# A change to a kernel

A Trainium2 kernel in Tile. Each change is traced through the code before it is run; then its result is given, and at the end why.

## The inputs

From the reference program:

~~~python
kernel_name = 'mk_sandwich_d1_jaxref_r4_050e3d'
_drawn_inputs = setup_inputs
def setup_inputs(seed: int=0):
    np.random.seed(seed)
    _w = jnp.asarray
    def _L0_attn_setup():
        import jax, jax.numpy as jnp
        import numpy as np
        H = 1024
        D = H // 4
        key = jax.random.key(seed)
        k1, k2, k3, k4, k5 = jax.random.split(key, 5)
        x = jax.random.normal(k1, (4, 1024, H), dtype=jnp.float32)
        s_in = 1.0 / np.sqrt(H)
        Wqkv = jax.random.normal(k2, (H, 3 * D), dtype=jnp.float32) * s_in
        bqkv = jax.random.normal(k3, (3 * D,), dtype=jnp.float32) * 0.01
        Wo = jax.random.normal(k4, (D, H), dtype=jnp.float32) * (1.0 / np.sqrt(D))
        bo = jax.random.normal(k5, (H,), dtype=jnp.float32) * 0.01
        return {'x': x, 'Wqkv': Wqkv, 'bqkv': bqkv, 'Wo': Wo, 'bo': bo}
    _L0_attn_in = _L0_attn_setup()
    def _L0_ffn_setup():
        import jax, jax.numpy as jnp
        import numpy as np
        D = 1024
        F = 2752
        B, S = (4, 512)
        key = jax.random.key(seed)
        k_x, k_g, k_u, k_d = jax.random.split(key, 4)
        scale = 0.02
        return {'x': jax.random.normal(k_x, (B, S, D), dtype=jnp.float32), 'W_gate': jax.random.normal(k_g, (F, D), dtype=jnp.float32) * scale, 'W_up': jax.random.normal(k_u, (F, D), dtype=jnp.float32) * scale, 'W_down': jax.random.normal(k_d, (D, F), dtype=jnp.float32) * scale}
    _L0_ffn_in = _L0_ffn_setup()
    _d = {'L0_attn_x': _L0_attn_in['x'], 'L0_attn_Wqkv': _L0_attn_in['Wqkv'], 'L0_attn_bqkv': _L0_attn_in['bqkv'], 'L0_attn_Wo': _L0_attn_in['Wo'], 'L0_attn_bo': _L0_attn_in['bo'], 'L0_ffn_W_gate': _L0_ffn_in['W_gate'], 'L0_ffn_W_up': _L0_ffn_in['W_up'], 'L0_ffn_W_down': _L0_ffn_in['W_down']}
    _x0 = _d['L0_attn_x']
    _d['L0_attn_x'] = jax.random.normal(jax.random.fold_in(jax.random.key(seed), 1), (1, 2048, 1024), dtype=_x0.dtype)
    del _x0
    return _d
def setup_inputs(seed=0):
    import zlib
    import numpy as np
    out = dict(_drawn_inputs(seed))
    spreads = {}
    factors = {}
    for name, (base, spread) in spreads.items():
        noise = np.random.default_rng([zlib.crc32(name.encode()), seed]).standard_normal(out[name].shape)
        drawn = base * np.exp(spread * noise) if base else spread * noise
        out[name] = jnp.asarray(drawn.astype(out[name].dtype))
    for name, factor in factors.items():
        out[name] = (out[name] * factor).astype(out[name].dtype)
    return out
~~~

## The kernel

This version passes the check below.

~~~python
from contextlib import ExitStack
import concourse.bass as bass
import concourse.tile as tile
from concourse import mybir
from concourse.masks import make_identity
from concourse._compat import with_exitstack
F32 = mybir.dt.float32
F32R = mybir.dt.float32r
AF = mybir.ActivationFunctionType
ALU = mybir.AluOpType
AX = mybir.AxisListType
PSUM = bass.MemoryType.PSUM
P = 128
T = 2048
C = 1024
D = 256
F = 2752
NT = T // P
NC_ = C // P
G = 512
NG = T // G
TB = G // P
FB = F // P
FR = F - FB * P
NKB = T // P
EPS = 1e-5
NPAIR = 10
HS = ("A11", "A12", "A22", "S1", "S2", "S3", "S4")
@with_exitstack
def block_kernel(ctx, tc, x, wqk, wv, bqk, bv, wo, bo, wgu, wlast, wd, out):
    nc = tc.nc
    def pool(name, side=None, **kw):
        return tc.alloc_tile_pool(name=name, bufs=1, side=side, reuse_waits="tile", **kw)
    def tl(p, shape, dt, name):
        return p.tile(shape, dt, tag=name, name=name, bufs=1)
    cpool = pool("const")
    ident = tl(cpool, [P, P], F32, "ident")
    make_identity(nc, ident)
    bqk_s = tl(cpool, [P, 4], F32, "bqk_s")
    bv_s = tl(cpool, [P, D], F32, "bv_s")
    bo_s = tl(cpool, [P, C], F32, "bo_s")
    mhalf = tl(cpool, [P, 16], F32, "mhalf")[:, 0:1]
    nc.vector.memset(mhalf, -0.5)
    ys = [tl(cpool, [P, 32], F32, f"ys{i}") for i in range(2 * TB)]
    NSM = 8
    small = [tl(cpool, [P, 32], F32, f"small{i}") for i in range(NSM)]
    small_n = [0]
    def small_tile():
        small_n[0] += 1
        return small[small_n[0] % NSM]
    bank_pool = pool("banks", space=PSUM)
    bank = [tl(bank_pool, [P, 512], F32, f"bank{i}") for i in range(8)]
    dram = ctx.enter_context(tc.tile_pool(name="dram", bufs=1, space=bass.MemoryType.DRAM))
    q_d = [tl(dram, [P, 2, G], F32, f"q_d{g}") for g in range(NG)]
    xT_d = [tl(dram, [C, G], F32, f"xT_d{g}") for g in range(NG)]
    at_d = [tl(dram, [P, C], F32, f"at_d{t}") for t in range(NT)]
    x1_d = [tl(dram, [P, C], F32, f"x1_d{t}") for t in range(NT)]
    hd = [[{n: tl(dram, [P, 512], F32, f"hd{s}_{p}_{n}") for n in HS} for p in range(NPAIR)] for s in range(2)]
    xs_d = [[tl(dram, [P, C], F32, f"xs_d{c}_{k}") for k in range(2)] for c in range(NC_ // 2)]
    td = [{n: tl(dram, [P, 512], F32, f"td{p}_{n}") for n in ("T1", "T2", "T3", "T4")} for p in range(NPAIR)]
    hr_d = [[tl(dram, [P, 512], F32, f"hr_d{s}_{k}") for k in range(2)] for s in range(2)]
    hl_d = [[tl(dram, [FR, 512], F32, f"hl_d{s}_{k}") for k in range(2)] for s in range(2)]
    a1 = tl(cpool, [P, 8, 2, 512], F32R, "a1")
    a2 = tl(cpool, [P, 8, 2, 512], F32R, "a2")
    f4 = [tl(cpool, [P, C], F32, f"f4_{i}") for i in range(5)]
    f2p = [tl(cpool, [P, C], F32, f"f2p{i}") for i in range(2)]
    f2 = [f2p[i // 2][:, (i % 2) * 512 : (i % 2) * 512 + 512] for i in range(4)] + [tl(cpool, [P, 512], F32, "f2_4")]
    rpool = pool("right", side="right")
    kx = tl(rpool, [P, 8, 2, 512], F32R, "kx")
    wvo = tl(rpool, [P, 4, 2, 512], F32R, "wvo")
    qa = tl(rpool, [P, 2, 2, 512], F32R, "qa")
    def slot(t, i):
        return t[:, i, :, :]
    def f32(ap):
        return ap.bitcast(F32)
    def split(hi, lo, src, lo_engine=None):
        nc.scalar.copy(hi, src)
        (lo_engine or nc.vector).tensor_tensor(lo, src, f32(hi), ALU.subtract)
    def norm_stats(halves, pin=None):
        s = small_tile()
        for i, h in enumerate(halves):
            b = nc.vector.bn_stats(s[:, 6 * i : 6 * i + 6], h)
            if pin:
                pin(b)
        nc.vector.bn_aggr(s[:, 12:14], s[:, 0:12])
        nc.vector.tensor_scalar(s[:, 14:15], s[:, 13:14], EPS, None, ALU.add)
        nc.gpsimd.tensor_tensor(s[:, 15:16], s[:, 14:15], mhalf, ALU.pow)
        return s[:, 12:13], s[:, 15:16], s
    def norm_rows(t, scalar):
        m, r, s = norm_stats([t[:, 0:512], t[:, 512:1024]])
        if scalar:
            nc.gpsimd.tensor_scalar(s[:, 16:17], m, r, -1.0, ALU.mult, ALU.mult)
            nc.scalar.activation(t, t, AF.Identity, bias=s[:, 16:17], scale=r)
        else:
            nc.vector.tensor_scalar(t, t, m, r, ALU.subtract, ALU.mult)
    def transpose_rows(t, dst, tb, banks):
        for hf in range(2):
            b = banks[hf]
            for j in range(4):
                cb = 4 * hf + j
                nc.tensor.transpose(b[:, j * P : (j + 1) * P], t[:, cb * P : (cb + 1) * P], ident)
            src = b.rearrange("p (j t) -> p j t", j=4)
            cols = slice(tb * P, (tb + 1) * P)
            split(dst[:, 4 * hf : 4 * hf + 4, 0, cols], dst[:, 4 * hf : 4 * hf + 4, 1, cols], src)
    def mm3(o, w, m, first, last):
        nc.tensor.matmul(o, w[0], m[0], start=first, stop=False)
        nc.tensor.matmul(o, w[0], m[1], start=False, stop=False)
        nc.tensor.matmul(o, w[1], m[0], start=False, stop=last)
    def kT(d, g):
        return slot(kx, 4 * d + g)
    vt = a1.rearrange("p a b c -> p (a b c)").rearrange("p (k h d) -> p k h d", h=2, d=D)
    xin, wraw, qst = f4[0:4], [f4[4], f2p[1]], f2[0:2]
    vst = [f2[4][:, 0:D], f2[4][:, D:]]
    wv_s = wvo.rearrange("p a b c -> p (a b c)").rearrange("p (k h d) -> p k h d", h=2, d=D)
    wqk_pool = pool("wqk", side="right")
    wqk_s = [tl(wqk_pool, [P, 8, 2, P], F32R, f"wqk{i}") for i in range(4)]
    x0_pool = pool("x0")
    xT = [tl(x0_pool, [P, 8, 2, G], F32R, "xT0"), a2]
    def load_x(t):
        nc.sync.dma_start(xin[t % TB], x[t * P : (t + 1) * P, :])
    raw_n = [0]
    WARM = 28
    def load_wqk(i):
        r = wraw[raw_n[0] % 2].rearrange("p (c f) -> p c f", f=P)
        raw_n[0] += 1
        nc.scalar.dma_start(r, wqk[i])
        split(wqk_s[i][:, :, 0, :], wqk_s[i][:, :, 1, :], r)
    def load_wv(i):
        r = wraw[raw_n[0] % 2].rearrange("p (c f) -> p c f", f=D)
        raw_n[0] += 1
        nc.scalar.dma_start(r, wv[:, 4 * i : 4 * i + 4, :])
        split(wv_s[:, 4 * i : 4 * i + 4, 0, :], wv_s[:, 4 * i : 4 * i + 4, 1, :], r)
    def prep1(t, banks):
        r = xin[t % TB]
        norm_rows(r, False)
        transpose_rows(r, xT[(t // TB) % 2], t % TB, banks)
        if t + TB < NT:
            load_x(t + TB)
    def qk(g, i, b):
        xg = xT[g % 2]
        for c in range(8):
            mm3(b, (wqk_s[i][:, c, 0, :], wqk_s[i][:, c, 1, :]), (xg[:, c, 0, :], xg[:, c, 1, :]), c == 0, c == 7)
        if i < 2 or g == 0:
            dst = kT(i, g) if i < 2 else qa[:, i - 2, :, :]
            nc.scalar.activation(dst[:, 0, :], b, AF.Identity, bias=bqk_s[:, i : i + 1])
            nc.vector.scalar_tensor_tensor(dst[:, 1, :], b, bqk_s[:, i : i + 1], f32(dst[:, 0, :]), ALU.add, ALU.subtract)
        else:
            s = qst[i % 2]
            nc.scalar.activation(s, b, AF.Identity, bias=bqk_s[:, i : i + 1])
            nc.sync.dma_start(q_d[g][:, i - 2, :], s)
    def v_block(g, tb, b):
        xg = xT[g % 2]
        cols = slice(tb * P, (tb + 1) * P)
        for c in range(8):
            nc.tensor.matmul(b, xg[:, c, 0, cols], wv_s[:, c, :, :].rearrange("p a f -> p (a f)"), start=(c == 0), stop=False)
            nc.tensor.matmul(b[:, D:], xg[:, c, 1, cols], wv_s[:, c, 0, :], start=False, stop=(c == 7))
        k = g * TB + tb
        s = vst[tb % 2]
        nc.vector.tensor_tensor(s, b[:, :D], bv_s, ALU.add)
        nc.vector.tensor_tensor(s, b[:, D:], s, ALU.add)
        split(vt[:, k, 0, :], vt[:, k, 1, :], s)
    for _ in range(WARM):
        nc.tensor.transpose(bank[5][:, 0:P], ident, ident)
    load_x(0)
    load_wv(0)
    load_x(1)
    load_wv(1)
    load_x(2)
    load_x(3)
    nc.scalar.dma_start(bv_s, bv.partition_broadcast(P))
    nc.scalar.dma_start(bqk_s, bqk)
    for tb in range(TB):
        prep1(tb, (bank[2 * (tb % 2)], bank[2 * (tb % 2) + 1]))
        load_wqk(tb)
        v_block(0, tb, bank[6 + tb % 2])
    nc.scalar.dma_start(bo_s, bo.partition_broadcast(P))
    qraw = f4[4].rearrange("p (d q) -> p d q", d=2)
    pair = [(f4[0], f4[1]), (f4[2], f4[3]), (f2p[0], f2p[1])]
    wo_s = wvo.rearrange("p a b c -> p (a b c)").rearrange("p (d h c) -> p d h c", d=2, h=2)
    pT = [a2[:, 4 * i : 4 * i + 4, :, :].rearrange("p a b c -> p (a b c)").rearrange("p (k h q) -> p k h q", h=2, q=P) for i in range(2)]
    o_s = [f2[4][:, 0:D], f2[4][:, D:]]
    EARLY = 2 * TB
    def q_load(g):
        nc.sync.dma_start(qraw, q_d[g])
        split(qs[g % 2][:, :, 0, :], qs[g % 2][:, :, 1, :], qraw)
    def scores(i, j):
        cols = slice((i % TB) * P, (i % TB + 1) * P)
        q = qs[(i // TB) % 2]
        for d in range(2):
            k = kT(d, j)
            mm3(bank[j], (q[:, d, 0, cols], q[:, d, 1, cols]), (k[:, 0, :], k[:, 1, :]), d == 0, d == 1)
        nc.vector.tensor_reduce(ys[i % 4][:, j : j + 1], bank[j], AX.X, ALU.max)
    def softmax(i):
        s = ys[i % 4]
        nc.vector.tensor_reduce(s[:, 4:5], s[:, 0:4], AX.X, ALU.max)
        nc.vector.tensor_scalar(s[:, 5:6], s[:, 4:5], -1.0 / 16.0, None, ALU.mult)
        for j in range(4):
            nc.scalar.activation(p_s[:, j * 512 : j * 512 + 512], bank[j], AF.Exp, bias=s[:, 5:6], scale=1.0 / 16.0, accum_out=s[:, 8 + j : 9 + j])
        nc.vector.tensor_reduce(s[:, 12:13], s[:, 8:12], AX.X, ALU.add)
        nc.vector.reciprocal(s[:, 13:14], s[:, 12:13])
    def turn(i, j):
        b = bank[(4, 7)[j % 2]]
        for n in range(4):
            k = 4 * j + n
            nc.tensor.transpose(b[:, n * P : (n + 1) * P], p_s[:, k * P : (k + 1) * P], ident)
        d = pT[i % 2][:, 4 * j : 4 * j + 4, :, :]
        split(d[:, :, 0, :], d[:, :, 1, :], b.rearrange("p (n q) -> p n q", n=4))
    def attend(i):
        b = bank[6]
        p = pT[i % 2]
        for k in range(NKB):
            nc.tensor.matmul(b, p[:, k, 0, :], vt[:, k, :, :].rearrange("p h d -> p (h d)"), start=(k == 0), stop=False)
            nc.tensor.matmul(b[:, D:], p[:, k, 1, :], vt[:, k, 0, :], start=False, stop=(k == NKB - 1))
        o = o_s[i % 2]
        nc.scalar.copy(o, b[:, :D])
        nc.vector.tensor_tensor(o, b[:, D:], o, ALU.add)
    def turn_o(i):
        b = bank[5][:, 0:D]
        for d in range(2):
            nc.tensor.transpose(b[:, d * P : (d + 1) * P], o_s[i % 2][:, d * P : (d + 1) * P], ident)
        split(oTs[i % 2][:, :, 0, :], oTs[i % 2][:, :, 1, :], b.rearrange("p (d q) -> p d q", d=2))
    def proj(i):
        a = pair[i % 3][0] if i < EARLY else f4[i % 2]
        oT = oTs[i % 2]
        for h, b in ((1, bank[5]), (0, bank[7])):
            cols = slice(h * 512, h * 512 + 512)
            for d in range(2):
                mm3(b, (oT[:, d, 0, :], oT[:, d, 1, :]), (wo_s[:, d, 0, cols], wo_s[:, d, 1, cols]), d == 0, d == 1)
            nc.vector.scalar_tensor_tensor(a[:, cols], b, ys[i % 4][:, 13:14], bo_s[:, cols], ALU.mult, ALU.add)
        if i >= EARLY:
            nc.sync.dma_start(at_d[i], a)
    def residual(t, a, xt):
        m, r, s = norm_stats([a[:, 0:512], a[:, 512:1024]], tc.keep_in_program_order if t >= EARLY else None)
        nc.gpsimd.tensor_scalar(s[:, 16:17], m, r, -1.0, ALU.mult, ALU.mult)
        nc.scalar.activation(a, a, AF.Identity, bias=s[:, 16:17], scale=r)
        (nc.gpsimd if t >= EARLY else nc.vector).tensor_tensor(xt, xt, a, ALU.add)
        nc.sync.dma_start(x1_d[t], xt)
        m, r, s = norm_stats([xt[:, 0:512], xt[:, 512:1024]])
        nc.gpsimd.tensor_scalar(s[:, 16:17], m, r, -1.0, ALU.mult, ALU.mult)
        nc.scalar.activation(a, xt, AF.Identity, bias=s[:, 16:17], scale=r)
    for g in range(NG):
        for i in range(4):
            qk(g, i, bank[4 + i % 2])
            if g + 1 < NG:
                prep1((g + 1) * TB + i, (bank[2 * (i % 2)], bank[2 * (i % 2) + 1]))
        if 0 < g < NG - 1:
            for tb in range(TB):
                v_block(g, tb, bank[6 + tb % 2])
    x0_pool.release()
    wqk_pool.release()
    wpool = pool("w")
    wr = [tl(wpool, [P, C], F32, f"wr{i}") for i in range(2)]
    qb = tl(wpool, [P, 2, 2, 512], F32R, "qb")
    spool = pool("s")
    p_s = tl(spool, [P, T], F32, "p_s")
    oTs = [tl(spool, [P, 2, 2, P], F32R, f"oTs{i}") for i in range(2)]
    xe = tl(spool, [P, C], F32, "xe")
    xpool = pool("xb", side="right")
    xb = tl(xpool, [P, 8, 2, 512], F32R, "xb")
    qs = [qa, qb]
    for j in range(4):
        scores(0, j)
    softmax(0)
    q_load(1)
    for tb in range(TB):
        v_block(NG - 1, tb, bank[6 + tb % 2])
    for d in range(2):
        nc.scalar.dma_start(f4[d], wo[d * P : (d + 1) * P, :])
        split(wo_s[:, d, 0, :], wo_s[:, d, 1, :], f4[d])
    def xpose(t, a, b, banks):
        for hf in range(2):
            o = banks[hf]
            for j in range(4):
                cb = 4 * hf + j
                nc.tensor.transpose(o[:, j * P : (j + 1) * P], a[:, cb * P : (cb + 1) * P], ident)
            s = b[:, hf * 512 : hf * 512 + 512]
            nc.scalar.copy(s, o)
            d = xT_d[t // TB][hf * 512 : hf * 512 + 512, (t % TB) * P : (t % TB + 1) * P]
            nc.sync.dma_start(d.rearrange("(j p) t -> p j t", p=P), s.rearrange("p (j t) -> p j t", j=4))
    def two(t):
        return t.rearrange("p (j n) -> p j n", j=2)
    def by_half(t):
        return t.rearrange("p (j c) h n -> p j c h n", j=2)
    def load_xq(r, g, cb):
        nc.sync.dma_start(two(r), xT_d[g].rearrange("(j c p) t -> c p j t", j=2, p=P)[cb])
    def split_xq(dst, cb, r):
        d = by_half(dst)
        split(d[:, :, cb, 0, :], d[:, :, cb, 1, :], two(r))
    q2 = [qa, qb]
    XQ = {"B11": (xb, 0), "B21": (xb, 4), "T1": (kx, 0), "T3": (kx, 4), "T4": (a1, 0), "B22": (a1, 4)}
    def xq(name, cb):
        if name == "T2":
            return q2[cb // 2][:, cb % 2, :, :]
        t, c = XQ[name]
        return t[:, c + cb, :, :]
    def split_x(name, cb, src):
        d = xq(name, cb)
        split(d[:, 0, :], d[:, 1, :], src)
    L, R = slice(0, 512), slice(512, 1024)
    def sum_x(r1, r2):
        add = lambda o, a, b, op: nc.vector.tensor_tensor(o, a, b, op)
        add(r2[:, R], r2[:, R], r2[:, L], ALU.subtract)
        add(r2[:, L], r2[:, L], r1[:, L], ALU.subtract)
        add(r1[:, L], r2[:, R], r1[:, L], ALU.add)
        add(r1[:, R], r1[:, R], r1[:, L], ALU.subtract)
    def build_x(g, cb, r1, r2):
        load_xq(r1, g, cb)
        load_xq(r2, g + 1, cb)
        split_xq(xb, cb, r1)
        split_x("B22", cb, r2[:, R])
        sum_x(r1, r2)
        split_x("T2", cb, r1[:, L])
        split_xq(kx, cb, r2)
        split_x("T4", cb, r1[:, R])
    pin = tc.keep_in_program_order
    def split_later(dst, src):
        pin(nc.scalar.copy(dst[:, :, 0, :], src))
        pin(nc.vector.tensor_tensor(dst[:, :, 1, :], src, f32(dst[:, :, 0, :]), ALU.subtract))
    def first_load(cb, r1, r2):
        load_xq(r1, 0, cb)
        load_xq(r2, 1, cb)
    def first_sums(cb, r1, r2):
        split_later(by_half(xb)[:, :, cb], two(r1))
        sum_x(r1, r2)
        nc.sync.dma_start(xs_d[cb][0], r1)
        nc.sync.dma_start(xs_d[cb][1], r2)
    class First:
        def __init__(self, dst, halves):
            self.dst, self.halves = dst, halves
        def load(self, r):
            self.r = r
            for h, d in zip((L, R), self.halves):
                nc.sync.dma_start(r[:, h], d)
        def use(self):
            split_later(self.dst, two(self.r))
    t13 = [First(by_half(kx)[:, :, cb], (xs_d[cb][1][:, L], xs_d[cb][1][:, R])) for cb in range(4)]
    t2 = [First(q2[n], (xs_d[2 * n][0][:, L], xs_d[2 * n + 1][0][:, L])) for n in range(2)]
    t4 = [First(by_half(a1)[:, :, cb], (xs_d[cb][0][:, R], xT_d[1][(4 + cb) * P : (5 + cb) * P, :])) for cb in range(4)]
    class Ring:
        def __init__(self, tiles):
            self.idle = list(tiles)
        def get(self):
            return self.idle.pop(0)
        def free(self, t):
            self.idle.append(t)
    flat = lambda t: t.rearrange("p a b c -> p (a b c)")
    slots = Ring([])
    raws = Ring([f4[4], f2p[0], f2p[1], wr[0]])
    raws2 = Ring([])
    class Feeder:
        def __init__(self):
            self.loads, self.preps = [], []
        def pump(self):
            went = True
            while went:
                went = False
                if self.loads and self.loads[0][0]():
                    self.loads.pop(0)[1]()
                    went = True
                if self.preps and self.preps[0][0]():
                    self.preps.pop(0)[1]()
                    went = True
    feed = Feeder()
    class Slot:
        t = None
        def need(self):
            assert self.t is not None
            return self.t
        def done(self):
            slots.free(self.t)
            self.t = None
            feed.pump()
    def w4(t):
        return t.rearrange("p (c h f) -> p c h f", h=2, f=P)
    def d4(t):
        return t.rearrange("p (x h n) -> p x h n", x=2, h=2)
    class Pair:
        def __init__(self, *src):
            self.src = src
            self.s = {}
            one, two_, three, four = Slot(), Slot(), Slot(), Slot()
            self.slot = [one, two_, three, four]
            self.at = {"A11": (one, 0), "A12": (one, 4), "S2": (two_, 0), "S1": (two_, 4), "S3": (three, 0), "S4": (three, 4), "A22": (four, 0)}
        def queue_load(self):
            feed.loads.append((lambda: len(raws.idle) >= 2, self.load))
        def load(self):
            self.r = [raws.get(), raws.get()]
            for r, w in zip(self.r, self.src):
                nc.sync.dma_start(r.rearrange("p (c f) -> p c f", f=P), w)
            self.loaded = True
        loaded = False
        def put(self, slot, src, c0=0):
            if c0 == 0:
                slot.t = slots.get()
            n = src.shape[1] // P
            d = w4(slot.t)[:, c0 : c0 + n]
            split(d[:, :, 0, :], d[:, :, 1, :], src.rearrange("p (c f) -> p c f", f=P))
        def prep(self, i):
            g1, g2 = self.r
            if i == 0:
                self.put(self.slot[0], g1)
            elif i == 1:
                s2 = f2[4]
                nc.vector.tensor_tensor(g1[:, L], g1[:, L], g2[:, L], ALU.subtract)
                nc.vector.tensor_tensor(g2[:, L], g2[:, L], g2[:, R], ALU.add)
                nc.vector.tensor_tensor(s2, g2[:, R], g1[:, L], ALU.subtract)
                nc.vector.tensor_tensor(g1[:, R], g1[:, R], s2, ALU.subtract)
                self.put(self.slot[1], s2)
                self.put(self.slot[1], g2[:, L], 4)
            elif i == 2:
                self.put(self.slot[2], g1)
                raws.free(g1)
            else:
                self.put(self.slot[3], g2[:, R])
                raws.free(g2)
        def queue_prep(self, i):
            feed.preps.append((lambda: self.loaded and len(slots.idle) > 0, lambda: self.prep(i)))
    class Single(Pair):
        def __init__(self, src):
            self.src = src
            self.one = Slot()
            self.at = {"A11": (self.one, 0), "A12": (self.one, 4)}
        def queue_load(self):
            feed.loads.append((lambda: len(raws.idle) >= 1, self.load))
        def load(self):
            self.r = raws.get()
            nc.sync.dma_start(self.r.rearrange("p (c f) -> p c f", f=P), self.src)
            self.loaded = True
        def prep(self, i):
            self.put(self.one, self.r)
            raws.free(self.r)
    class Step:
        def __init__(self, t, s, half=False):
            self.src, self.half = (t, s), half
            self.slot = Slot()
        loaded = False
        def queue(self):
            feed.loads.append((lambda: len(raws.idle) >= 1, self.load))
            feed.preps.append((lambda: self.loaded and len(slots.idle) > 0, self.prep))
        def load(self):
            self.r = r = raws.get()
            t, s = self.src
            if self.half:
                nc.sync.dma_start(r[0:FR, L], t)
                nc.sync.dma_start(r[0:FR, R], s)
                nc.sync.dma_start(r[FR : 2 * FR, R], s)
            else:
                nc.sync.dma_start(r[:, L], t)
                nc.sync.dma_start(r[:, R], s)
            self.loaded = True
        def prep(self):
            self.slot.t = slots.get()
            v, r = d4(self.slot.t), self.r
            if self.half:
                nc.gpsimd.memset(f32(v[FR : 2 * FR, 1, 1, :]), 0.0)
                nc.scalar.copy(v[:, 1, 0, :], r[:, R])
                nc.vector.tensor_tensor(v[0:FR, 1, 1, :], r[0:FR, R], f32(v[0:FR, 1, 0, :]), ALU.subtract)
                split(v[0:FR, 0, 0, :], v[FR : 2 * FR, 0, 0, :], r[0:FR, L])
            else:
                split(v[:, :, 0, :], v[:, :, 1, :], two(r))
            raws.free(r)
    def mmc(o, w, m, first, last, chained, pin=lambda m: m):
        for n, (i, j) in enumerate(((0, 0), (0, 1), (1, 0))):
            one = nc.tensor.matmul(o, w[i], m[j], start=first and n == 0, stop=last and n == 2, skip_group_check=chained)
            if n == 0:
                pin(one)
    def prod(o, w, a, b, first=True):
        slot, c0 = w.at[a]
        v = w4(slot.need())
        for cb in range(4):
            x = xq(b, cb)
            mmc(o, (v[:, c0 + cb, 0, :], v[:, c0 + cb, 1, :]), (x[:, 0, :], x[:, 1, :]), first and cb == 0, cb == 3, not first)
    def add(o, a, b, op=ALU.add):
        nc.vector.tensor_tensor(o, a, b, op)
    def silu(o, a):
        nc.scalar.activation(o, a, AF.Silu)
    def gate_up(s, p, wg, wu, bg, jobs):
        ag, au, cg, cu = bg
        g11, g12, g22, g21, u11, u12, u22 = tmp[0:7]
        job = list(jobs)
        def background():
            if job:
                job.pop(0)()
        def put(name, t):
            nc.sync.dma_start(hd[s][p][name], t)
        prod(ag, wg, "A11", "B11")
        nc.scalar.copy(g11, ag)
        prod(au, wu, "A11", "B11")
        nc.scalar.copy(u11, au)
        background()
        prod(cg, wg, "A12", "B21")
        wg.slot[0].done()
        add(g11, cg, g11)
        silu(g11, g11)
        prod(cu, wu, "A12", "B21")
        wu.slot[0].done()
        add(u11, cu, u11)
        add(g11, g11, u11, ALU.mult)
        put("A11", g11)
        background()
        prod(ag, wg, "S2", "T2", False)
        nc.scalar.copy(g12, ag)
        prod(au, wu, "S2", "T2", False)
        nc.scalar.copy(u12, au)
        prod(cg, wg, "S1", "T1")
        wg.slot[1].done()
        prod(cu, wu, "S1", "T1")
        wu.slot[1].done()
        background()
        prod(ag, wg, "S3", "T3", False)
        nc.scalar.copy(g22, ag)
        add(g22, cg, g22)
        silu(g22, g22)
        prod(au, wu, "S3", "T3", False)
        nc.scalar.copy(u22, au)
        add(u22, cu, u22)
        add(g22, g22, u22, ALU.mult)
        put("A22", g22)
        background()
        prod(ag, wg, "A22", "T4", False)
        wg.slot[3].done()
        silu(g21, ag)
        prod(au, wu, "A22", "T4", False)
        wu.slot[3].done()
        add(g21, au, g21, ALU.mult)
        put("A12", g21)
        prod(cg, wg, "S4", "B22", False)
        wg.slot[2].done()
        add(g12, cg, g12)
        silu(g12, g12)
        prod(cu, wu, "S4", "B22", False)
        wu.slot[2].done()
        add(u12, cu, u12)
        add(g12, g12, u12, ALU.mult)
        add(u22, g12, g22)
        add(u12, g11, g12, ALU.subtract)
        add(u11, u22, g11, ALU.subtract)
        add(g12, g21, u11, ALU.subtract)
        put("S1", u22)
        put("S3", u12)
        put("S2", u11)
        put("S4", g12)
    def gate_up_rest(s, wp, wu, bg):
        ap, au, cp, cu = bg
        g11, g12, g22, g21, u11, u12, u22 = tmp[0:7]
        prod(ap, wp, "A11", "B11")
        nc.scalar.copy(g11, ap)
        prod(au, wu, "A11", "B11")
        nc.scalar.copy(u12, au)
        prod(cp, wp, "A12", "B21")
        wp.slot[0].done()
        add(g11, cp, g11)
        silu(g11, g11)
        prod(cu, wu, "A11", "T1")
        prod(ap, wp, "S2", "T2", False)
        nc.scalar.copy(g12, ap)
        prod(au, wu, "A12", "B21", False)
        add(g11, au, g11, ALU.mult)
        nc.sync.dma_start(hr_d[s][0], g11)
        prod(cp, wp, "S1", "T1")
        wp.slot[1].done()
        prod(cu, wu, "A12", "B22", False)
        wu.one.done()
        add(u12, cu, u12)
        prod(ap, wp, "S3", "T3", False)
        nc.scalar.copy(g22, ap)
        add(u22[:FR, :], cp[FR : 2 * FR, :], g22[FR : 2 * FR, :])
        add(g22[:FR, :], cp[:FR, :], g22[:FR, :])
        silu(g22[:FR, :], g22[:FR, :])
        add(g22[:FR, :], g22[:FR, :], u22[:FR, :], ALU.mult)
        nc.sync.dma_start(hl_d[s][1], g22[:FR, :])
        prod(ap, wp, "A22", "T4", False)
        wp.slot[3].done()
        silu(g21[:FR, :], ap[:FR, :])
        add(g21[:FR, :], ap[FR : 2 * FR, :], g21[:FR, :], ALU.mult)
        nc.sync.dma_start(hl_d[s][0], g21[:FR, :])
        prod(cp, wp, "S4", "B22", False)
        wp.slot[2].done()
        add(g12, cp, g12)
        silu(g12, g12)
        add(g12, g12, u12, ALU.mult)
        nc.sync.dma_start(hr_d[s][1], g12)
    def load_down(p):
        for r, fb in zip(f4[0:2], (p, p + NPAIR)):
            nc.sync.dma_start(r, wd[fb * P : (fb + 1) * P, :])
    def down_weights(p):
        r1, r2 = f4[0:2]
        pin(nc.vector.tensor_tensor(r2[:, R], r2[:, R], r1[:, R], ALU.subtract))
        add(r1[:, R], r1[:, R], r1[:, L], ALU.subtract)
        add(r1[:, L], r2[:, R], r1[:, L])
        add(r2[:, L], r2[:, L], r1[:, L], ALU.subtract)
        for n, t in (("T1", r1[:, R]), ("T3", r2[:, R]), ("T2", r1[:, L]), ("T4", r2[:, L])):
            nc.sync.dma_start(td[p][n], t)
    def wd_half(fb, j):
        return wd[fb * P : fb * P + (P if fb < FB else FR), j * 512 : j * 512 + 512]
    class Down:
        def __init__(self, s):
            def steps(a, t):
                return [Step(t(p), hd[s][p][a]) for p in range(NPAIR)]
            def rest(k, j):
                return [Step(wd_half(2 * NPAIR, j), hr_d[s][k]), Step(wd_half(FB, j), hl_d[s][k], True)]
            p3 = steps("S4", lambda p: wd_half(p + NPAIR, 1))
            self.groups = [
                ("a", True, steps("A11", lambda p: wd_half(p, 0))),
                ("c", True, steps("A12", lambda p: wd_half(p + NPAIR, 0)) + rest(0, 0)),
                ("a", False, steps("S2", lambda p: td[p]["T2"])),
                ("c", True, steps("S1", lambda p: td[p]["T1"])),
                ("a", False, steps("S3", lambda p: td[p]["T3"])),
                ("a", False, steps("A22", lambda p: td[p]["T4"]) + rest(1, 0)),
                ("c", False, p3[:2]),
                ("a", True, rest(1, 1)),
                ("c", False, p3[2:] + rest(0, 1)),
            ]
        def queue(self):
            for _, _, steps in self.groups:
                for st_ in steps:
                    st_.queue()
    def mm_step(o, step, t, first, last, chained, pin=lambda m: m):
        v = d4(step.slot.need())
        cols = slice(t * P, (t + 1) * P)
        if step.half:
            pin(nc.tensor.matmul(o, v[:, 1, 0, cols], v[:, 0, 0, :], start=first, stop=False, skip_group_check=chained))
            nc.tensor.matmul(o, v[:, 1, 1, cols], v[:, 0, 0, :], start=False, stop=last, skip_group_check=chained)
        else:
            mmc(o, (v[:, 1, 0, cols], v[:, 1, 1, cols]), (v[:, 0, 0, :], v[:, 0, 1, :]), first, last, chained, pin)
    LATE = 5
    def run_steps(banks, steps, first, out, job=None, late=0):
        n = len(steps) - late
        for i in range(n):
            for t in range(TB):
                mm_step(banks[t], steps[i], t, first and i == 0, i == len(steps) - 1, not first)
                if i == len(steps) - 1:
                    out(t)
            steps[i].slot.done()
            if job and i % 3 == 2:
                job()
        for t in range(TB) if late else ():
            for i in range(n, len(steps)):
                mm_step(banks[t], steps[i], t, False, i == len(steps) - 1, not first, tc.keep_in_program_order)
            out(t)
        for i in range(n, len(steps)):
            steps[i].slot.done()
    def finish(t, s, yt, spare=None):
        xt_ = raws2.get() if spare is None else spare
        if spare is None:
            nc.sync.dma_start(xt_, x1_d[t])
        nc.vector.bn_aggr(s[:, 12:14], s[:, 0:12])
        nc.vector.tensor_scalar(s[:, 14:15], s[:, 13:14], EPS, None, ALU.add)
        nc.gpsimd.tensor_tensor(s[:, 15:16], s[:, 14:15], mhalf, ALU.pow)
        nc.vector.tensor_scalar(s[:, 16:17], s[:, 12:13], -1.0, None, ALU.mult)
        nc.scalar.activation(yt[:, R], yt[:, R], AF.Identity, bias=s[:, 16:17])
        nc.vector.tensor_scalar(yt[:, L], yt[:, L], s[:, 12:13], None, ALU.subtract)
        for i, h in enumerate((L, R)):
            nc.vector.scalar_tensor_tensor(xt_[:, h], yt[:, h], s[:, 15:16], xt_[:, h], ALU.mult, ALU.add)
            (nc.sync if spare is None or i == 0 else nc.scalar).dma_start(out[t * P : (t + 1) * P, h], xt_[:, h])
        if spare is None:
            raws2.free(xt_)
    def run_down(s, dn, A, B, x1, jobs):
        job = list(jobs)
        def background():
            if job:
                job.pop(0)()
        def stats(k, h):
            nc.vector.bn_stats(ys[k][:, 6 * h : 6 * h + 6], y[k][:, (L, R)[h]])
        def copy(k, h, b):
            nc.scalar.copy(y[k][:, (L, R)[h]], b)
        def onto(k, h, b):
            add(y[k][:, (L, R)[h]], b, y[k][:, (L, R)[h]])
        def after_p1(t):
            copy(t, 0, A[t])
        def after_p2(t):
            onto(t, 0, B[t])
            stats(t, 0)
        def after_p6(t):
            copy(t, 1, A[t])
        def after_p7(t):
            copy(TB + t, 1, A[t])
            onto(TB + t, 1, B[t])
        def after_p4(t):
            copy(TB + t, 0, A[t])
            stats(TB + t, 0)
        def after_rest(t):
            onto(TB + t, 1, A[t])
            stats(TB + t, 1)
            finish((2 * s + 1) * TB + t, ys[TB + t], y[TB + t], x1[TB + t])
        def after_p3(t):
            onto(t, 1, B[t])
            stats(t, 1)
            finish(2 * s * TB + t, ys[t], y[t], x1[t])
        outs = [after_p1, after_p2, after_p6, lambda t: None, after_p7, after_p4, lambda t: None, after_rest, after_p3]
        for i, ((which, first, steps), o) in enumerate(zip(dn.groups, outs)):
            run_steps(A if which == "a" else B, steps, first, o, background, LATE if i == len(outs) - 1 else 0)
        for j in job:
            j()
    X, Y = bank[0:4], bank[4:8]
    half = []
    for s in range(2):
        pairs = [tuple(Pair(wgu[p, m], wgu[p + NPAIR, m]) for m in range(2)) for p in range(NPAIR)]
        rest = Pair(wgu[2 * NPAIR, 0], wlast), Single(wgu[2 * NPAIR, 1])
        dn = Down(s)
        half.append((pairs, rest, dn))
        for wg, wu in pairs:
            wg.queue_load()
            wu.queue_load()
            for i in range(4):
                wg.queue_prep(i)
                wu.queue_prep(i)
        for w in rest:
            w.queue_load()
        wp, wu = rest
        wp.queue_prep(0)
        wu.queue_prep(0)
        for i in range(1, 4):
            wp.queue_prep(i)
        dn.queue()
    room = [(f4[2], f4[3]), (wr[1], xe)]
    for i in range(NT):
        more = i + 1 < NT
        if i % TB == 0 and TB <= i < NT - TB:
            q_load(i // TB + 1)
        turn(i, 0)
        turn(i, 1)
        if more:
            scores(i + 1, 0)
            scores(i + 1, 1)
        turn(i, 2)
        turn(i, 3)
        if more:
            scores(i + 1, 2)
            scores(i + 1, 3)
            softmax(i + 1)
        if i < EARLY:
            nc.sync.dma_start(pair[i % 3][1], x[i * P : (i + 1) * P, :])
        if i > 0:
            turn_o(i - 1)
        if i == NT - 1:
            for f in order[:4]:
                f.use()
        attend(i)
        if i > 0:
            proj(i - 1)
        if 2 <= i < EARLY + 2:
            xpose(i - 2, *pair[(i - 2) % 3], (bank[6], bank[5]))
        if 0 < i <= EARLY:
            residual(i - 1, *pair[(i - 1) % 3])
        cb = i - EARLY - 3
        if 0 <= cb < 4:
            first_sums(cb, *room[cb % 2])
        if 0 <= cb + 1 < 4:
            first_load(cb + 1, *room[(cb + 1) % 2])
        if i == NT - 4:
            feed.pump()
        if i == NT - 2:
            for n in range(2):
                slots.free(flat(a2[:, 2 * n : 2 * n + 2, :, :]))
            feed.pump()
            order = [t2[0], t13[0], t13[1], t13[2], t2[1], t13[3]] + t4
            spare = f4[2], f4[3], wr[1], xe
            for f, r in zip(order, spare):
                f.load(r)
    turn_o(NT - 1)
    proj(NT - 1)
    last = f4[2], f4[3], wr[1], bo_s
    for n in range(4, 8):
        order[n].load(last[n % 4])
    spool.release()
    xipool = pool("xi")
    xi = [tl(xipool, [P, C], F32, f"xi{i}") for i in range(4)]
    y = f4[0:4] + xi
    tmp = [xi[i // 2][:, (i % 2) * 512 : (i % 2) * 512 + 512] for i in range(8)]
    for n in range(2, 4):
        slots.free(flat(a2[:, 2 * n : 2 * n + 2, :, :]))
    for n in range(2):
        slots.free(flat(wvo[:, 2 * n : 2 * n + 2, :, :]))
    feed.pump()
    def late(p):
        return EARLY + p if 0 <= p < NT - EARLY else None
    def first(p):
        if p == 0:
            for n in range(4, 6):
                order[n].use()
                order[n + 4].load(last[n % 4])
    def ahead(p):
        if p == 0:
            for n in range(6, 10):
                order[n].use()
            raws2.free(wr[1])
            raws2.free(bo_s)
        if late(p - 1):
            xpose(late(p - 1), *f4[2:4], Y[0:2])
        if late(p):
            nc.sync.dma_start(f4[2], at_d[late(p)])
            nc.sync.dma_start(f4[3], x[late(p) * P : (late(p) + 1) * P, :])
        down_weights(p)
    def behind(p):
        if p + 1 < NPAIR:
            load_down(p + 1)
        if late(p):
            residual(late(p), *f4[2:4])
    load_down(0)
    for s in range(2):
        pairs, rest, dn = half[s]
        bg, other = (X, Y) if s == 0 else (Y, X)
        for p in range(NPAIR):
            jobs = [] if s else [lambda: first(p), lambda: ahead(p), lambda: behind(p)]
            gate_up(s, p, *pairs[p], bg, jobs)
        gate_up_rest(s, *rest, bg)
        def next_x(cb):
            r1, r2 = raws2.get(), raws2.get()
            build_x(2, cb, r1, r2)
            raws2.free(r1)
            raws2.free(r2)
        if s == 0:
            run_down(s, dn, other, bg, 2 * TB * [None], [lambda cb=cb: next_x(cb) for cb in range(4)])
        else:
            xpool.release()
            x1pool = pool("x1", side="right")
            x1 = [tl(x1pool, [P, C], F32, f"x1_{k}") for k in range(2 * TB)]
            run_down(s, dn, other, bg, x1, [lambda k=k: nc.sync.dma_start(x1[k], x1_d[2 * TB + k]) for k in range(2 * TB)])
    xipool.release()
    wpool.release()
    x1pool.release()
    rpool.release()
    bank_pool.release()
    cpool.release()
def kernel(L0_attn_x, L0_attn_Wqkv, L0_attn_bqkv, L0_attn_Wo, L0_attn_bo, L0_ffn_W_gate, L0_ffn_W_up, L0_ffn_W_down):
    import numpy as np
    import concourse.bacc as bacc
    from concourse.bass_utils import run_bass_kernel_spmd
    def blocks(w):
        return w.reshape(NC_, P, -1, P).transpose(2, 1, 0, 3)
    x, w, b = np.asarray(L0_attn_x), np.asarray(L0_attn_Wqkv), np.asarray(L0_attn_bqkv)
    wgt, wut = np.asarray(L0_ffn_W_gate).T, np.asarray(L0_ffn_W_up).T
    arrays = {
        "x": x.reshape(T, C),
        "wqk": blocks(np.concatenate([w[:, D : 2 * D], w[:, :D]], axis=1)),
        "wv": w[:, 2 * D :].reshape(NC_, P, D).transpose(1, 0, 2),
        "bqk": np.concatenate([b[D : 2 * D], b[:D]]).reshape(4, P).T,
        "bv": b[2 * D :],
        "wo": np.asarray(L0_attn_Wo),
        "bo": np.asarray(L0_attn_bo),
        "wgu": np.stack([blocks(wgt[:, : FB * P]), blocks(wut[:, : FB * P])], axis=1),
        "wlast": blocks(np.concatenate([wgt[:, FB * P :], wut[:, FB * P :]], axis=1))[0],
        "wd": np.asarray(L0_ffn_W_down).T,
    }
    arrays = {n: np.ascontiguousarray(a) for n, a in arrays.items()}
    nc = bacc.Bacc("TRN2", target_bir_lowering=False, num_devices=1, dynamic_dma_scratch_size=2048)
    args = [nc.dram_tensor(n, a.shape, mybir.dt.from_np(a.dtype), kind="ExternalInput").ap() for n, a in arrays.items()]
    out = nc.dram_tensor("out", (T, C), F32, kind="ExternalOutput").ap()
    with tile.TileContext(nc, schedule_with_timeline_sim=True) as tc:
        block_kernel(tc, *args, out)
    r = run_bass_kernel_spmd(nc, [arrays], core_ids=[0])
    return r.results[0]["out"].reshape(x.shape)
~~~

## The check

Each version is built for the chip and then run in the instruction-level simulator with its race detector on. The run must end, and the outputs must be finite and agree with the reference within bounds. A version can fail by a data race, a semaphore race, a deadlock, NaN or inf, wrong values, a read of memory that it has not written, or a refusal by the build. The simulator fills memory that was never written with NaN and refuses most reads of bytes that still belong to an earlier tile. Tile gives a tile its slot at its first write; tiles of one tag take their slots in the order in which the code first writes them, while other ready work may be reordered; a deadlock over slots is found when the kernel is built. The race detector takes semaphore waits and drains, with what follows from them, as order. Queue order serves between TensorE's matmuls and transposes, except in the row-tile case below; on another engine it does not order a compute instruction's write after an earlier compute instruction's read, whatever the distance. It also counts as data races, when nothing orders them, two engines on one PSUM bank and 32-partition quadrant, reads included; two matmuls from different row tiles of one tiling mode into one bank and quadrant; and two Pool instructions in which different Q7 cores both read or both write the same 16 partitions, the cores being counted from each operand's start partition. A wait on an engine's compute instruction covers its earlier compute instructions. Most reads of SBUF or PSUM bytes last written under another tensor's name are refused, padding included.

## Change 1, to the kernel above

~~~diff
--- before.py
+++ after.py
@@ -82,12 +82,16 @@
             b = nc.vector.bn_stats(s[:, 6 * i : 6 * i + 6], h)
             if pin:
                 pin(b)
-        nc.vector.bn_aggr(s[:, 12:14], s[:, 0:12])
-        nc.vector.tensor_scalar(s[:, 14:15], s[:, 13:14], EPS, None, ALU.add)
+        b = nc.vector.bn_aggr(s[:, 12:14], s[:, 0:12])
+        if pin:
+            pin(b)
+        b = nc.vector.tensor_scalar(s[:, 14:15], s[:, 13:14], EPS, None, ALU.add)
+        if pin:
+            pin(b)
         nc.gpsimd.tensor_tensor(s[:, 15:16], s[:, 14:15], mhalf, ALU.pow)
         return s[:, 12:13], s[:, 15:16], s
-    def norm_rows(t, scalar):
-        m, r, s = norm_stats([t[:, 0:512], t[:, 512:1024]])
+    def norm_rows(t, scalar, pin=None):
+        m, r, s = norm_stats([t[:, 0:512], t[:, 512:1024]], pin)
         if scalar:
             nc.gpsimd.tensor_scalar(s[:, 16:17], m, r, -1.0, ALU.mult, ALU.mult)
             nc.scalar.activation(t, t, AF.Identity, bias=s[:, 16:17], scale=r)
@@ -125,14 +129,9 @@
         raw_n[0] += 1
         nc.scalar.dma_start(r, wqk[i])
         split(wqk_s[i][:, :, 0, :], wqk_s[i][:, :, 1, :], r)
-    def load_wv(i):
-        r = wraw[raw_n[0] % 2].rearrange("p (c f) -> p c f", f=D)
-        raw_n[0] += 1
-        nc.scalar.dma_start(r, wv[:, 4 * i : 4 * i + 4, :])
-        split(wv_s[:, 4 * i : 4 * i + 4, 0, :], wv_s[:, 4 * i : 4 * i + 4, 1, :], r)
     def prep1(t, banks):
         r = xin[t % TB]
-        norm_rows(r, False)
+        norm_rows(r, False, tc.keep_in_program_order)
         transpose_rows(r, xT[(t // TB) % 2], t % TB, banks)
         if t + TB < NT:
             load_x(t + TB)
@@ -148,31 +147,108 @@
             s = qst[i % 2]
             nc.scalar.activation(s, b, AF.Identity, bias=bqk_s[:, i : i + 1])
             nc.sync.dma_start(q_d[g][:, i - 2, :], s)
-    def v_block(g, tb, b):
+    def v_products(g, tb, b, run, pin=lambda i: i):
         xg = xT[g % 2]
         cols = slice(tb * P, (tb + 1) * P)
-        for c in range(8):
-            nc.tensor.matmul(b, xg[:, c, 0, cols], wv_s[:, c, :, :].rearrange("p a f -> p (a f)"), start=(c == 0), stop=False)
-            nc.tensor.matmul(b[:, D:], xg[:, c, 1, cols], wv_s[:, c, 0, :], start=False, stop=(c == 7))
+        for h, c in [(h, c) for r in range(0, 8, run) for h in range(2) for c in range(r, r + run)]:
+            if h == 0:
+                pin(nc.tensor.matmul(b, xg[:, c, 0, cols], wv_s[:, c, :, :].rearrange("p a f -> p (a f)"), start=(c == 0), stop=False))
+            else:
+                pin(nc.tensor.matmul(b[:, D:], xg[:, c, 1, cols], wv_s[:, c, 0, :], start=False, stop=(c == 7)))
+    def v_out(g, tb, b, pin=lambda i: i):
         k = g * TB + tb
         s = vst[tb % 2]
-        nc.vector.tensor_tensor(s, b[:, :D], bv_s, ALU.add)
-        nc.vector.tensor_tensor(s, b[:, D:], s, ALU.add)
-        split(vt[:, k, 0, :], vt[:, k, 1, :], s)
-    for _ in range(WARM):
-        nc.tensor.transpose(bank[5][:, 0:P], ident, ident)
-    load_x(0)
-    load_wv(0)
+        pin(nc.vector.tensor_tensor(s, b[:, :D], bv_s, ALU.add))
+        pin(nc.vector.tensor_tensor(s, b[:, D:], s, ALU.add))
+        pin(nc.scalar.copy(vt[:, k, 0, :], s))
+        pin(nc.vector.tensor_tensor(vt[:, k, 1, :], s, f32(vt[:, k, 0, :]), ALU.subtract))
+    def v_block(g, tb, b):
+        v_products(g, tb, b, 1)
+        v_out(g, tb, b)
+    pin = tc.keep_in_program_order
+    L, R = slice(0, 512), slice(512, 1024)
+    nc.sync.dma_start(xin[0][:, L], x[0:P, L])
+    nc.scalar.dma_start(xin[0][:, R], x[0:P, R])
     load_x(1)
-    load_wv(1)
+    for i, r in enumerate(wraw):
+        nc.scalar.dma_start(r.rearrange("p (c f) -> p c f", f=D), wv[:, 4 * i : 4 * i + 4, :])
     load_x(2)
     load_x(3)
     nc.scalar.dma_start(bv_s, bv.partition_broadcast(P))
     nc.scalar.dma_start(bqk_s, bqk)
-    for tb in range(TB):
-        prep1(tb, (bank[2 * (tb % 2)], bank[2 * (tb % 2) + 1]))
-        load_wqk(tb)
-        v_block(0, tb, bank[6 + tb % 2])
+    nc.scalar.copy(ys[0][:, 0:1], mhalf)
+    warm = qa[:, 0, 0, 0:P]
+    nc.scalar.copy(warm, ident)
+    for _ in range(WARM):
+        nc.tensor.matmul(bank[5][:, 0:P], warm, warm, start=True, stop=True)
+    def hi(dst, src):
+        pin(nc.scalar.copy(dst, src))
+    def lo(dst, src, h):
+        pin(nc.vector.tensor_tensor(dst, src, f32(h), ALU.subtract))
+    def split_wv(i):
+        r = wraw[i].rearrange("p (c f) -> p c f", f=D)
+        w = wv_s[:, 4 * i : 4 * i + 4]
+        hi(w[:, :, 0, :], r)
+        lo(w[:, :, 1, :], r, w[:, :, 0, :])
+    def turned(tb, h):
+        b = bank[2 * (tb % 2) + h].rearrange("p (j t) -> p j t", j=4)
+        d = xT[0][:, 4 * h : 4 * h + 4, :, tb * P : (tb + 1) * P]
+        hi(d[:, :, 0, :], b)
+        lo(d[:, :, 1, :], b, d[:, :, 0, :])
+    def turn_x(tb):
+        for h in range(2):
+            for j in range(4):
+                cb = 4 * h + j
+                pin(nc.tensor.transpose(bank[2 * (tb % 2) + h][:, j * P : (j + 1) * P], xin[tb][:, cb * P : (cb + 1) * P], ident))
+    def stats(tb):
+        return norm_stats([xin[tb][:, L], xin[tb][:, R]], pin)
+    def normed(tb, h, st):
+        r = xin[tb][:, h]
+        pin(nc.vector.tensor_scalar(r, r, st[0], st[1], ALU.subtract, ALU.mult))
+    def normed_scalar(tb, st):
+        m, r, q = st
+        nc.gpsimd.tensor_scalar(q[:, 16:17], m, r, -1.0, ALU.mult, ALU.mult)
+        pin(nc.scalar.activation(xin[tb], xin[tb], AF.Identity, bias=q[:, 16:17], scale=r))
+    vb = bank[6:8]
+    st = stats(0)
+    normed(0, L, st)
+    normed(0, R, st)
+    turn_x(0)
+    split_wv(0)
+    turned(0, 0)
+    turned(0, 1)
+    v_products(0, 0, vb[0], 4, pin)
+    st = stats(1)
+    split_wv(1)
+    load_x(TB)
+    normed(1, slice(0, C), st)
+    turn_x(1)
+    st = stats(2)
+    turned(1, 0)
+    turned(1, 1)
+    v_out(0, 0, vb[0], pin)
+    v_products(0, 1, vb[1], 8, pin)
+    load_x(TB + 1)
+    load_wqk(0)
+    normed_scalar(2, st)
+    turn_x(2)
+    st = stats(3)
+    turned(2, 0)
+    turned(2, 1)
+    v_out(0, 1, vb[1], pin)
+    v_products(0, 2, vb[0], 8, pin)
+    load_x(TB + 2)
+    load_wqk(1)
+    normed_scalar(3, st)
+    turn_x(3)
+    turned(3, 0)
+    turned(3, 1)
+    v_out(0, 2, vb[0], pin)
+    v_products(0, 3, vb[1], 8, pin)
+    load_x(TB + 3)
+    load_wqk(2)
+    v_out(0, 3, vb[1], pin)
+    load_wqk(3)
     nc.scalar.dma_start(bo_s, bo.partition_broadcast(P))
     qraw = f4[4].rearrange("p (d q) -> p d q", d=2)
     pair = [(f4[0], f4[1]), (f4[2], f4[3]), (f2p[0], f2p[1])]
~~~

### Trace

1. The diff, in its order.
 - `norm_stats`: `bn_aggr` and `tensor_scalar` are also pinned when `pin` is given. `norm_rows` takes a `pin`.
 - `load_wv` is removed. `prep1` passes `tc.keep_in_program_order`.
 - `v_block` is split into `v_products` (run length, pin) and `v_out` (pin).
 - Names `pin`, `L`, `R` appear earlier. The first x load is cut into two halves on two queues. Both wv halves are loaded into `wraw[0]` and `wraw[1]`.
 - `ys[0][:, 0:1]` gets a copy of `mhalf`. The warm-up becomes 28 matmuls on `qa[:, 0, 0, 0:P]` into `bank[5]`.
 - The `prep1`/`load_wqk`/`v_block` loop for g = 0 is replaced by a hand-written sequence over banks 0 to 3 and 6, 7, `xT[0]`, `wv_s`, `vt` and `xin`.

2. Pins in `norm_stats`. Could the added order make a cycle? Within one call the order is `bn_stats` twice, `bn_aggr`, `tensor_scalar`, then the unpinned GpSimd power. Each data dependency points back in the written order, and the pins point the same way. All tiles have their own tag with `bufs=1`, so no slot wait points forward. `residual` for t >= 8 gains the same two pins, also in written order. No cycle appears.

3. `v_products` flags. With run 8 the list is (0,0)..(0,7), (1,0)..(1,7). `start` is true only at h = 0, c = 0, which writes all 512 columns of the bank. The others add. `stop` falls on (1,7), the last. With run 4 it is h = 0 for c 0..3, h = 1 for c 0..3, h = 0 for c 4..7, h = 1 for c 4..7. Again one start, first, and one stop, last. The group is opened once per bank, so by the Trainium skill's PSUM page the `first_mm` clear cannot hit another open group. The sums are right as long as the operands are.

4. Warm-up. `nc.scalar.copy(warm, ident)` writes 128 float32r columns of `qa`, under that name, before the matmuls read them. `ident` was written by `make_identity`. Both operands are [128, 128] in SBUF and the output is 128 columns of bank 5. `qk(0, 2, ...)` overwrites `qa` later, a write after read that the framework tracks. `mhalf` is memset before the scalar copy reads it, and `ys[0][:, 0]` is rewritten by `scores` before any use. This place closes.

5. `xin` reuse. `load_x(TB)` writes `xin[0]` after `turn_x(0)` in the text. `load_x(TB + 1)` follows `turn_x(1)`, `load_x(TB + 2)` follows `turn_x(2)`, and `load_x(TB + 3)` follows `turn_x(3)`. Each tile's last read precedes its reload, so a tracked wait stands between. The two half loads of `xin[0]` cover columns 0..511 and 512..1023, so `stats(0)` has all its bytes.

6. Statistics handles. `normed(1, ...)` uses `st` from `stats(1)`, and `stats(2)` is assigned after it. `normed_scalar(2, st)` comes before `stats(3)`. The eight `small` tiles are not exhausted. Each handle belongs to its row block.

7. Banks 6 and 7. Bank 6: products tb 0, `v_out(0, 0)`, products tb 2, `v_out(0, 2)`. Bank 7: products tb 1, `v_out(0, 1)`, products tb 3, `v_out(0, 3)`. Banks 0/1 and 2/3 alternate for the transposes, and `turned` of one block precedes `turn_x` of the block two later. The orders hold.

8. `wraw` reuse. `load_wqk(0)` takes `raw_n` 0, hence `wraw[0]`, which `split_wv(0)` has already read. `load_wqk(1)` takes `wraw[1]`, read by `split_wv(1)` earlier in the text. These are tracked as well.

9. Who writes `wv_s` before its first read? The writer is `split_wv(i)` with `w = wv_s[:, 4 * i : 4 * i + 4]`. So `split_wv(0)` writes chunks 0, 1, 2, 3 and `split_wv(1)` writes chunks 4, 5, 6, 7. The written sequence at the start is:
 - `turn_x(0)`
 - `split_wv(0)`
 - `turned(0, 0)`, `turned(0, 1)`
 - `v_products(0, 0, vb[0], 4, pin)`
 - `st = stats(1)`
 - `split_wv(1)`
 
 `v_products(0, 0, ..., 4, pin)` does not stop after one run: `for r in range(0, 8, run)` gives r = 0 and r = 4. At r = 4 the first matmul is c = 4 with moving operand `wv_s[:, 4, :, :]`. Later ones reach c = 7, and the h = 1 ones read `wv_s[:, c, 0, :]` for 4..7.

10. Does anything earlier fill those bytes? `wv_s` is a view of `wvo`, [P, 4, 2, 512], 4096 values per partition. Chunk c covers values 512c to 512c+511, so chunks 4..7 are the upper 2048 values, `wvo[:, 2:4]`. `load_wv`, which wrote them before the first `v_block`, is gone. The DMAs in `for i, r in enumerate(wraw)` write `f4[4]` and `f2p[1]`, not `wvo`. `warm` lies in `qa`, another tile. `wo_s` shares `wvo` but is written only after the QKV phase. No writer precedes.

11. Could scheduling rescue it by running `split_wv(1)` first? Dependencies follow the order in which instructions are traced: the matmuls are traced first, so the later `hi`/`lo` of `split_wv(1)` are writes after a read and must wait for them. The matmuls are pinned as well. The c = 4..7 reads therefore precede the writes on every schedule. It is not a race, since the pair is ordered, only the wrong way round. The slot exists because `split_wv(0)` wrote part of `wvo`, so no slot deadlock arises.

12. Consequence: bytes read by the c = 4 matmul hold the simulator's NaN fill. They would spread into bank 6, then into `vt[:, 0]` and every attention row. The x side, `xT[0]` chunks 4..7, is complete after `turned(0, 1)`, so only the weight operand is at fault.

13. Weighing: steps 2 to 8 leave no race, hang or refusal. Step 9 is certain on every schedule and comes at the very start of the run. The forecast is a failure by reading never-written memory in `wv_s` chunks 4..7; the NaN that follows is its symptom, and reporting it as NaN is the nearest alternative.

Verdict before the run: it reads memory that it has not written, or goes out of bounds (chance of passing: 3 in 100).

### Result

The version read memory that it had not written, or went out of bounds.

~~~text
RuntimeError: Attempt to read data for sbuf tensor wvo_347 (id: 38) accessed memory that's uninitialized
~~~

## Trying a fix

Step 9 found this fault: `wvo_347` is the tile behind `wv_s`, whose chunks 4 to 7 `v_products(0, 0, vb[0], 4, pin)` reads before `split_wv(1)` fills them. The repair must trace those writes first while keeping the runs of four.

~~~diff
--- before.py
+++ after.py
@@ -218,7 +218,7 @@
     turned(0, 0)
     turned(0, 1)
-    v_products(0, 0, vb[0], 4, pin)
     st = stats(1)
     split_wv(1)
+    v_products(0, 0, vb[0], 4, pin)
     load_x(TB)
     normed(1, slice(0, C), st)
~~~

Both halves of `wv_s` are now traced before their first reader, so chunks 4 to 7 get a read after write, while the first eight matmuls need only chunks 0 to 3. TensorE still runs `turn_x(0)`, the products, then `turn_x(1)`, and no tile or slot is added. `split_wv(1)` depends only on its load, so no cycle arises. A fault later in the run, hidden by this early stop, is the remaining risk. Chance of passing: 90 in 100.

The patched version passed the check.

The patch cures the fault: the writes of the upper weights now precede their first reader. The run confirms this in the simulator (the patched version was not run on a chip). The code shows no order given up and no other place to mend. The forecast's "depends only on its load" is false: the `lo` of `split_wv(1)` also reads what its `hi` wrote, and both are pinned behind earlier work.

## Why change 1 failed

The deciding rule comes from the check's text: a version can fail by a read of memory that it has not written. A write traced after that read cannot help, since dependencies follow the written order. Before the change, both `load_wv` calls stood ahead of the first `v_block`.

By the code a chip would be harmed too: those matmuls would take whatever SBUF held as weights, and V block 0 feeds every attention row (not run).

The trace in hindsight. The forecast was right. Steps 9 to 11 decided it and hold: the range expanded to r = 0 and r = 4 against the later `split_wv(1)`, no other writer, no rescue by scheduling. The result settles whether refusal or NaN is reported first: the read itself was refused, so the spread described in step 12 was never reached. The failing run does not test all of steps 2 to 8, but the patched version keeps those bank, `wraw` and `xin` orders and passed.

To carry over. When a load-and-split is divided into parts interleaved with the products that use them, expand the consumer's loop fully and check that every chunk it reads is written earlier in the text; a run-length argument does not limit the range.
